# A change to a kernel

A Trainium2 kernel in raw Bass. Each change is traced through the code before it is run; then its result is given, and at the end why.

## The inputs

From the reference program:

~~~python
kernel_name = 'mk_hybrid_d1_jaxref_r4_ea9ce1'
~~~

The reference program's inputs, by name, type and shape:

~~~text
L0_attn_a_x: float32 [4, 1024, 512]
L0_attn_a_in_proj_w: float32 [2192, 512]
L0_attn_a_conv_w: float32 [1152, 4]
L0_attn_a_conv_b: float32 [1152]
L0_attn_a_dt_bias: float32 [16]
L0_attn_a_A_log: float32 [16]
L0_attn_a_D: float32 [16]
L0_attn_a_norm_w: float32 [1024]
L0_attn_a_out_proj_w: float32 [512, 1024]
L0_attn_b_in_proj_w: float32 [512, 2368]
L0_attn_b_conv_w: float32 [1280, 4]
L0_attn_b_conv_b: float32 [1280]
L0_attn_b_A_log: float32 [64]
L0_attn_b_D: float32 [64]
L0_attn_b_dt_bias: float32 [64]
L0_attn_b_norm_w: float32 [1024]
L0_attn_b_out_proj_w: float32 [1024, 512]
L0_ffn_in_gamma: float32 [512]
L0_ffn_in_beta: float32 [512]
L0_ffn_agg_w: float32 [512, 512]
L0_ffn_agg_b: float32 [512]
L0_ffn_pn_gamma: float32 [512]
L0_ffn_pn_beta: float32 [512]
L0_ffn_d1_w: float32 [512, 2048]
L0_ffn_d1_b: float32 [2048]
L0_ffn_d2_w: float32 [2048, 512]
L0_ffn_d2_b: float32 [512]
L0_ffn_bc_w: float32 [512, 512]
L0_ffn_bc_b: float32 [512]
L0_ffn_gate_w: float32 [512, 512]
L0_ffn_gate_b: float32 [512]
L0_ffn_out_gamma: float32 [512]
L0_ffn_out_beta: float32 [512]
~~~

## The kernel

This version passes the check below. Parts that the changes do not touch are left out, as marked.

~~~python
from contextlib import ExitStack
import concourse.bass as bass
from concourse import mybir
F32 = mybir.dt.float32
F32R = mybir.dt.float32r
BF16 = mybir.dt.bfloat16
ALU = mybir.AluOpType
ACT = mybir.ActivationFunctionType
P = 128
DM = 512
KD = DM // P
E = 1024
KE = E // P
BATCH, SEQ = 4, 1024
TOK = BATCH * SEQ
SUP = 256
NSUP = TOK // SUP
SUP_PER_BATCH = SEQ // SUP
# ... lines 19 to 23 left out
FREE = 2
EXP_LN_TABLE = "natural_log_exp_and_others"
STORED = 16
class Signals:
# ... lines 28 to 33 left out
    def clear(self, eng):
        for s in self.named.values():
            eng.sem_clear(s)
# ... lines 37 to 46 left out
class Mixer:
    def __init__(self, tag, heads, head_dim, state, eps, gate_scale, conv_scale, gate_first):
# ... lines 49 to 55 left out
        self.blocks = [(E + b * P, P) for b in range(KE + 2 * state // P)]
# ... lines 57 to 62 left out
def build_constants(nc, ctx, ffn):
# ... lines 64 to 90 left out
    with nc.Block() as block:
# ... lines 92 to 102 left out
        def _(pool):
# ... lines 104 to 132 left out
            c["steps"] = k[0]
        @block.vector
        def _(dve):
            dve.wait_ge(made, c["steps"])
# ... lines 137 to 148 left out
def mixer_phase(nc, sig, before, cfg, c, first_mixer, psum, x_src, x_dst, w):
    H, HP, N, NS = cfg.H, cfg.HP, cfg.N, cfg.slots
    NB = len(cfg.blocks)
    NSET, R, ND = cfg.sets, cfg.rows, cfg.copies
    FOLD = 2 * N == P
# ... lines 154 to 160 left out
    with ctx:
# ... lines 162 to 178 left out
        xnT = sb("xnT", [P, KD, SUP])
        pre = sb("pre", [P, NB, HALO + SUP])
        cv = sb("cv", [P, NB, SUP])
        xs = sb("xs", [P, KE, SUP])
        bcs = sb("bcs", [P, 2, SUP])
        z_raw = sb("z_raw", [P, KE, SUP])
        zs = sb("zs", [P, KE, SUP])
# ... lines 186 to 225 left out
        raw_ready = sig("raw_ready")
        nabs_ready = sig("nabs_ready")
        sp_ready = sig("sp_ready")
        tap_ready = sig("tap_ready")
        conv_done = sig("conv_done")
        halo_done = sig("halo_done")
        z_ready = sig("z_ready")
        silu_done = sig("silu_done")
        zs_done = sig("zs_done")
        xt_ready = sig("xt_ready")
        bt_ready = sig("bt_ready")
        aa_ready = sig("aa_ready")
        xdt_done = sig("xdt_done")
        cs3_ready = sig("cs3_ready")
        hilo_ready = sig("hilo_ready")
        gt_ready = sig("gt_ready")
        l_side_ready = sig("l_side_ready")
        rhs_ready = [sig("rhs0_ready"), sig("rhs1_ready")]
        lhs_ready = sig("lhs_ready")
        e3_ready = sig("e3_ready")
        kcol_ready = sig("kcol_ready")
        kept = sig("kept")
        folded = sig("folded")
        y1_ready = sig("y1_ready")
        skip_done = sig("skip_done")
        y1x_ready = sig("y1x_ready")
        xw_ready = sig("xw_ready")
        dec_done = sig("dec_done")
        state_ready = sig("state_ready")
        seg_full = sig("seg_full")
        exp_done = sig("exp_done")
        m_ready = sig("m_ready")
        ydiag_done = sig("ydiag_done")
        y1_added = sig("y1_added")
        yz_done = sig("yz_done")
        sq_done = sig("sq_done")
        rs_ready = sig("rs_ready")
        rv_ready = sig("rv_ready")
        r1_ready = sig("r1_ready")
        out_done = sig("out_done")
        def spread(names, slots):
            return [names[len(names) * s // slots:len(names) * (s + 1) // slots] for s in range(slots)]
        blocks = [f"blk{b}" for b in range(NB)]
        fill0, fill1 = spread(["dt"] + blocks, NS), spread(["z1", "z2"], NS)
        b_and_g = ["BG"] if FOLD else ["BT", "GT"]
# ... lines 271 to 277 stand in the diff
            for p in range(NP):
                steps += fill0[2 * p] if nxt else []
                steps += [f"seg0.{p + 1}"] if p + 1 < NP else []
                steps += fill0[2 * p + 1] if nxt else []
# ... lines 282 to 289 stand in the diff
                steps += fill1[2 * p + 1] if nxt else []
                if p + 1 == NP:
                    steps += (["small0"] if nxt else []) + state_steps(1)
                if p == 0:
                    steps += ["ident1"]
                steps += [f"ydiag1.{2 * p}", f"ydiag1.{2 * p + 1}"]
            return steps
        def unit_bank(p, k):
# ... lines 298 to 308 stand in the diff
        assert len(loop_uses) % 2 == 0
        assert first_uses[-2:] == loop_uses[-2:] == (["small0"] + state_steps(1))[-2:]
        class Section:
            def __init__(self, uses, base, parity, i, n, ln, before):
                self.uses, self.base, self.parity = uses, base, parity
                self.i, self.n, self.ln, self.before = i, n, ln, before
            def full(self, name):
                return self.base + self.uses.index(name) + 1
            def bank(self, name):
                return work[(self.parity + self.uses.index(name)) % 2]
        FIRST = len(pro_steps)
        LOOP = FIRST + len(first_uses)
        LAST = LOOP + (NSUP - 2) * len(loop_uses)
        def prologue():
            return Section(pro_steps, 0, 0, None, 0, 1, None)
        def first():
            return Section(first_uses, FIRST, FIRST % 2, 0, 1, 2, (pro_steps[-2:], None, 0))
        def body(r):
            return Section(loop_uses, r * len(loop_uses) + LOOP, LOOP % 2, r + 1, r + 2, r + 3,
                           (loop_uses[-2:], r, r + 1))
        def last_but_one():
            sec = body(NSUP - 3)
            sec.ln = None
            return sec
        def last():
            return Section(last_uses, LAST, LOOP % 2, NSUP - 1, None, None, (loop_uses[-2:], NSUP - 2, NSUP - 1))
        def epilogue():
            return Section(epi_steps, LAST + len(last_uses), (LOOP + len(last_uses)) % 2, NSUP, None, None,
                           (last_uses[-2:], NSUP - 1, None))
        def freed(eng, name, i, n):
            if name[:3] == "xnT":
                eng.wait_ge(xnT_ready, FREE + n * 2 + int(name[3]) + 1)
            elif name == "dt":
# ... lines 342 to 351 stand in the diff
                eng.wait_ge(bt_ready, FREE + i + 1)
            elif name == "BG":
                eng.wait_ge(bt_ready, FREE + i + 1)
                eng.wait_ge(gt_ready, i + 1)
            elif name == "sums":
                eng.wait_ge(cs3_ready, n + 1)
            elif name == "GT":
                eng.wait_ge(gt_ready, i + 1)
            elif name == "small0":
                eng.wait_ge(hilo_ready, FREE + n * 2 + 1)
            elif name == "small1":
                eng.wait_ge(hilo_ready, FREE + i * 2 + 2)
            elif name[:4] == "yoff":
                eng.wait_ge(y1_ready, FREE + i * 4 + 2 * int(name[4]) + "ab".index(name[5]) + 1)
            elif name[:5] == "state":
                eng.wait_ge(state_ready, FREE + i * 4 + 2 * int(name[5]) + (2 if FOLD else "ab".index(name[6]) + 1))
            elif name in ("rs0", "prs"):
                eng.wait_ge(rs_ready, FREE + i * 2 + (name == "rs0"))
            elif name in ("rt0", "prt"):
                eng.wait_ge(rv_ready, FREE + i * 2 + (name == "rt0"))
            elif name in ("out0", "pout"):
                eng.wait_ge(out_done, FREE + i * 2 + (name == "out0"))
            else:
                raise ValueError(name)
        with nc.Block() as block:
            @block.sync
            def _(sp):
                for s in stored:
                    sp.sem_inc(s, STORED)
                sp.dma_start(x_in[:], xs_src[0]).then_inc(x_loaded, 16)
                w_cols = w["in_proj"].rearrange("(t p) n -> p t n", p=P)
                sp.dma_start(w_in[:, :, E:], w_cols[:, :, E:]).then_inc(xbc_loaded, 16)
                sp.dma_start(w_in[:, :, 0:E], w_cols[:, :, 0:E]).then_inc(z_loaded, 16)
                sp.dma_start(w_out[:], w["out_proj"].rearrange("(k p) n -> p k n", p=P)).then_inc(out_loaded, 16)
                if first_mixer:
                    for b in range(4):
                        for q in range(4):
                            sp.dma_start(c["masks"][32 * q:32 * q + 32, b], c["masked_bf"][32 * b:32 * b + 32]
                                         ).then_inc(c["masks_loaded"], 16)
                def load_x(m):
                    sp.wait_ge(xn_ready, FREE + 2 * m)
                    sp.dma_start(x_in[:], xs_src[m]).then_inc(x_loaded, 16)
                def load_res(i, j):
                    sp.wait_ge(stored[j], STORED + 16 * i)
# ... lines 396 to 399 left out
                def step(i, m, prev, nxt):
                    if m is not None:
                        load_x(m)
                    if prev is not None:
                        store(prev, 1)
                    load_res(i, 1)
                    store(i, 0)
                    if nxt is not None:
                        load_res(nxt, 0)
                load_x(1)
                load_res(0, 0)
                before.clear(sp)
                step(0, 2, None, 1)
                with sp.Fori(0, NSUP - 3) as r:
                    step(r + 1, r + 3, r, r + 2)
                step(NSUP - 2, None, NSUP - 3, NSUP - 1)
                step(NSUP - 1, None, NSUP - 2, None)
                store(NSUP - 1, 1)
                for s in stored:
                    sp.wait_ge(s, STORED + 16 * NSUP)
            @block.tensor
            def _(pe):
                def project(dst, col, m):
                    for k in range(KD):
                        mm = nc.tensor.matmul(dst, w_in[:, k, col:col + m], xnT[:, k, :],
                                              start=(k == 0), stop=(k == KD - 1))
                    return mm
                def b_times_c(bank):
                    for j in range(2):
                        mm = nc.tensor.matmul(bank[:, GCOL + j * P:GCOL + (j + 1) * P], bcs[0:N, 0, j * P:(j + 1) * P],
                                              bcs[0:N, 1, j * P:(j + 1) * P], start=True, stop=True)
                    return mm
                def use(name, sec):
                    i, n = sec.i, sec.n
                    idx = sec.uses.index(name)
                    if idx >= 2:
                        freed(pe, sec.uses[idx - 2], i, n)
                    elif sec.before:
                        names, bi, bn = sec.before
                        freed(pe, names[idx], bi, bn)
                    bank = sec.bank(name)
                    if name[:3] == "xnT":
                        j = int(name[3])
                        pe.wait_ge(xn_ready, FREE + 2 * n + j + 1)
                        for k in range(KD):
                            mm = nc.tensor.transpose(bank[:, k * P:(k + 1) * P], xn[:, j, k * P:(k + 1) * P], ident[:])
                    elif name == "dt":
                        pe.wait_ge(xnT_ready, FREE + 2 * n + 2)
                        for j in range(2):
                            for k in range(KD):
                                mm = nc.tensor.matmul(bank[:, j * H:(j + 1) * H], xnT[:, k, j * P:(j + 1) * P],
                                                      w_in[:, k, cfg.dt_col:cfg.dt_col + H],
                                                      start=(k == 0), stop=(k == KD - 1))
                    elif name[:3] == "blk":
# ... lines 454 to 462 stand in the diff
                        for q in range(4):
                            mm = nc.tensor.transpose(bank[:, q * P:(q + 1) * P],
                                                     xs[:, half * 4 + q, j * P:(j + 1) * P], ident[:])
                    elif name in ("BT", "BG"):
                        pe.wait_ge(silu_done, FREE + 2 * i + 2)
                        for j in range(2):
                            mm = nc.tensor.matmul(bank[:, j * N:(j + 1) * N], bcs[0:N, 0, j * P:(j + 1) * P],
                                                  ident[0:N, 0:N], start=True, stop=True)
                        if name == "BG":
                            mm = b_times_c(bank)
                    elif name == "sums":
                        pe.wait_ge(aa_ready, n + 1)
                        for k, tri in enumerate((tri_le, tri_gt, ones)):
                            mm = nc.tensor.matmul(bank[:, k * 2 * H:(k + 1) * 2 * H], tri[:],
                                                  aa[:, 0, :, :, 0, :].rearrange("p j g e -> p (j g) e"),
                                                  start=True, stop=True)
                    elif name == "GT":
                        pe.wait_ge(silu_done, FREE + 2 * i + 2)
                        mm = b_times_c(bank)
                    elif name[:5] == "small":
                        j = int(name[5])
                        if j == 0:
                            pe.wait_ge(aa_ready, n + 1)
                        for k in range(NSET):
                            for d in range(ND):
                                mm = nc.tensor.matmul(bank[d * P // ND:(d + 1) * P // ND, k * P:(k + 1) * P],
                                                      aa[:, d, j, 4 * k:min(NS, 4 * k + 4)].rearrange(
                                                          "p g a e -> p (g a e)"), tri_le[:], start=True, stop=True)
                    elif name[:4] == "yoff":
                        j, q = int(name[4]), "ab".index(name[5])
                        pe.wait_ge(state_ready, FREE + 2 * (2 * i + j))
                        if FOLD:
                            c_half = bcs[N:P, 0, j * P:(j + 1) * P] if q else bcs[0:N, 1, j * P:(j + 1) * P]
                            mm = nc.tensor.matmul(bank[:, :], c_half, state[q * N:(q + 1) * N, :], start=True, stop=True)
                        else:
                            mm = nc.tensor.matmul(bank[:, :], bcs[0:N, 1, j * P:(j + 1) * P],
                                                  state[0:N, q * 512:(q + 1) * 512], start=True, stop=True)
                    elif name[:5] == "state":
                        j = int(name[5])
                        pe.wait_ge(xw_ready, FREE + 2 * i + j + 1)
                        if FOLD:
                            for q in range(2):
                                mm = nc.tensor.matmul(bank[q * N:(q + 1) * N, :], bt[:, j, :],
                                                      xw[:, q * 512:(q + 1) * 512], start=True, stop=True)
                        else:
                            q = "ab".index(name[6])
                            mm = nc.tensor.matmul(bank[0:N, :], bt[:, j, :], xw[:, q * 512:(q + 1) * 512],
                                                  start=True, stop=True)
                    elif name in ("rs0", "prs"):
                        pe.wait_ge(sq_done, FREE + 2 * (2 * i + (name == "rs0")))
                        for b in range(KE):
                            q = b % 4
                            mm = nc.tensor.matmul(bank[32 * q:32 * q + 32, 0:P], ones[:, 0:32], sq[:, b, :],
                                                  start=(b < 4), stop=(b >= 4))
                    elif name in ("rt0", "prt"):
                        pe.wait_ge(rs_ready, FREE + 2 * i + (name == "rt0"))
                        mm = nc.tensor.matmul(bank[:, 0:1], rs[:], c["quad_row"][:], start=True, stop=True)
                    else:
                        pe.wait_ge(yz_done, FREE + 2 * (2 * i + (name == "out0")))
                        for k in range(KE):
                            mm = nc.tensor.matmul(bank[:, :], yz[:, k, :], w_out[:, k, :],
                                                  start=(k == 0), stop=(k == KE - 1))
                    mm.then_inc(work_full, 1)
                def seg_unit(tile, p):
# ... lines 527 to 529 left out
                    for k in range(4):
                        slot, half, r = unit_bank(p, k)
                        nc.tensor.matmul(seg[k // 2][:, (k % 2) * 512:(k % 2 + 1) * 512], c["lhs"][r:r + 32, p // 2, :],
                                         c["rhs"][p // 2][r:r + 32, 4 * half:4 * half + 4, :].rearrange("p h l -> p (h l)"),
# ... lines 534 to 540 left out
                                                  start=False, stop=True, skip_group_check=True)
                            if b == 0 and k % 2 == 1:
                                mm.then_inc(seg_full, 1)
                def ydiag_slot(tile, j, s):
                    pe.wait_ge(m_ready, FREE + tile * NS + s + 1)
                    if PADDED:
                        for e in range(2):
                            slot, odd, _ = unit_bank(s // 2, 2 * (s % 2) + e)
                            for q in range(4):
                                mm = nc.tensor.matmul(ybank[32 * q:32 * q + 32, slot * P:(slot + 1) * P],
                                                      xdt[:, j, 4 * slot + q, 16 * odd:16 * odd + 32],
                                                      decay[:, slot_buffer(j, s), 4 * e + q, :],
                                                      start=False, stop=True, skip_group_check=True)
                    else:
                        for b in range(4):
                            for q in range(2):
                                mm = nc.tensor.matmul(ybank[64 * q:64 * q + 64, (4 * s + b) * P:(4 * s + b + 1) * P],
                                                      xdt[:, j, 8 * s + 2 * b + q, :],
                                                      decay[:, slot_buffer(j, s), 4 * q + b, :],
                                                      start=False, stop=True, skip_group_check=True)
                    mm.then_inc(ydiag_done, 1)
                def ident_add(tile):
                    pe.wait_ge(y1x_ready, FREE + tile + 1)
                    pe.wait_ge(yz_done, FREE + 2 * tile)
                    if not cfg.gate_first:
                        pe.wait_ge(sq_done, FREE + 2 * tile)
                    for b in range(KE):
                        mm = nc.tensor.matmul(ybank[:, b * P:(b + 1) * P], y1[:, b * P:(b + 1) * P], ident[:],
                                              start=(b % 4 == 0), stop=False, is_transpose=True,
                                              skip_group_check=True)
                    mm.then_inc(y1_added, 1)
                def run(sec, steps):
                    for name in steps:
                        if is_use(name):
                            use(name, sec)
                        elif name[:5] == "ident":
                            ident_add(2 * sec.i + int(name[5]))
                        else:
                            kind, s = name.split(".")
                            j = int(kind[-1])
                            if kind[:3] == "seg":
                                seg_unit(2 * sec.i + j, int(s))
                            else:
                                if s == "0":
                                    pe.wait_ge(xdt_done, FREE + 2 * sec.i + j + 1)
# ... lines 586 to 594 stand in the diff
                with pe.Fori(0, NSUP - 3) as r:
                    run(body(r), schedule(True, True))
                run(last_but_one(), schedule(True, True))
                run(last(), schedule(True, False))
                run(epilogue(), epi_steps)
            @block.scalar
            def _(act):
                steps = Steps()
                def link(ins):
                    ins.then_inc(a_chain, 1)
                    act.wait_ge(a_chain, steps.next())
                def xnT_copy(sec, j):
                    act.wait_ge(work_full, sec.full(f"xnT{j}"))
                    nc.scalar.copy(xnT[:, :, j * P:(j + 1) * P],
                                   sec.bank(f"xnT{j}")[:, :].rearrange("p (k t) -> p k t", k=KD)
                                   ).then_inc(xnT_ready, 1)
                def softplus(sec):
                    act.wait_ge(nabs_ready, sec.n + 1)
                    link(nc.scalar.activation(sp_e[:], sp_e[:], ACT.Exp))
                    nc.scalar.activation(sp_e[:], sp_e[:], ACT.Ln, bias=1.0).then_inc(sp_ready, 1)
                def block_copy(sec, b):
                    m = cfg.blocks[b][1]
                    act.wait_ge(work_full, sec.full(f"blk{b}"))
                    if b == 0:
                        act.wait_ge(halo_done, FREE + sec.n)
                    bank = sec.bank(f"blk{b}")
                    nc.scalar.copy(pre[0:m, b, HALO:], bank[0:m, 0:SUP])
# ... lines 622 to 631 stand in the diff
                    act.wait_ge(xt_ready, FREE + 4 * n)
                    nc.scalar.activation(xs[:], cv[:, 0:KE, :], ACT.Silu).then_inc(silu_done, 1)
                    act.wait_ge(y1_ready, FREE + 4 * n)
                    if FOLD:
                        nc.scalar.activation(bcs[:, 0, :], cv[:, KE, :], ACT.Silu)
                        nc.scalar.activation(bcs[0:N, 1, :], cv[N:P, KE, :], ACT.Silu).then_inc(silu_done, 1)
                    else:
                        nc.scalar.activation(bcs[:], cv[:, KE:NB, :], ACT.Silu).then_inc(silu_done, 1)
                def gate_silu(i):
                    act.wait_ge(yz_done, FREE + 4 * i)
                    nc.scalar.activation(zs[:], z_raw[:], ACT.Silu, scale=cfg.gate_scale
                                         ).then_inc(zs_done, 1)
                    nc.scalar.preload_act_table_set(EXP_LN_TABLE)
                def xt_copy(sec, k):
                    j, half = divmod(k, 2)
                    act.wait_ge(work_full, sec.full(f"xT{k}"))
                    if k == 0:
                        act.wait_ge(skip_done, FREE + 2 * sec.i)
                        act.wait_ge(xdt_done, FREE + 2 * sec.i)
                    nc.scalar.copy(xt[:, j, half * 512:(half + 1) * 512], sec.bank(f"xT{k}")[:, :]
                                   ).then_inc(xt_ready, 1)
                def bt_copy(sec):
                    act.wait_ge(work_full, sec.full(b_and_g[0]))
                    act.wait_ge(state_ready, FREE + 4 * sec.i)
                    nc.scalar.copy(bt[:].rearrange("p j n -> p (j n)"), sec.bank(b_and_g[0])[:, 0:2 * N]
                                   ).then_inc(bt_ready, 1)
                def sums_exp(i):
                    act.wait_ge(cs3_ready, i + 1)
                    act.wait_ge(dec_done, FREE + 2 * i)
                    act.wait_ge(y1_ready, FREE + 4 * i)
                    nc.scalar.activation(e3[:], cs3[:], ACT.Exp).then_inc(e3_ready, 1)
                def slot_exp(sec, j, s):
                    tile = 2 * sec.i + j
                    act.wait_ge(seg_full, tile * NS + s + 1)
                    act.wait_ge(ydiag_done, FREE + 2 + tile * NS + s - 3)
                    nc.scalar.activation(decay[:, slot_buffer(j, s)].rearrange("p h l -> p (h l)"),
                                         seg[s % 2][:, :], ACT.Exp).then_inc(exp_done, 1)
                def square(tile):
                    for half in range(2):
                        cols = slice(half * 4, half * 4 + 4)
                        act.wait_ge(yz_done, FREE + 2 * tile + half + 1)
                        if half == 0:
                            act.wait_ge(rs_ready, FREE + tile)
                        src = yz[:, cols, :] if cfg.gate_first else \
                            ybank[:, half * 512:(half + 1) * 512].rearrange("p (b t) -> p b t", b=4)
                        nc.scalar.activation(sq[:, cols, :], src, ACT.Square).then_inc(sq_done, 1)
                def out_rsqrt(tile):
                    act.wait_ge(rv_ready, FREE + tile + 1)
                    act.wait_ge(out_done, FREE + tile)
                    link(nc.scalar.activation(rr[:], rv[:], ACT.Ln))
                    nc.scalar.activation(rr[:], rr[:], ACT.Exp, scale=-0.5).then_inc(r1_ready, 1)
                def fills(sec, names):
                    for name in names:
                        if name == "dt":
                            softplus(sec)
                        elif name[0] == "z":
                            z_copy(sec, name)
                        else:
# ... lines 690 to 696 stand in the diff
                    for k in range(4):
                        xt_copy(sec, k)
# ... lines 699 to 704 stand in the diff
                        out_rsqrt(2 * i - 1)
                    slot_exp(sec, 0, 1)
                    for p in range(NP):
                        if nxt:
                            fills(sec, fill0[2 * p])
                        if p + 1 < NP:
                            slot_exp(sec, 0, 2 * p + 2)
                            slot_exp(sec, 0, 2 * p + 3)
                        if nxt:
# ... lines 714 to 721 stand in the diff
                        if nxt:
                            fills(sec, fill1[2 * p])
                        if p + 1 < NP:
                            slot_exp(sec, 1, 2 * p + 2)
                            slot_exp(sec, 1, 2 * p + 3)
                        if nxt:
                            fills(sec, fill1[2 * p + 1])
                    if nxt:
                        sums_exp(sec.n)
                        silus(sec)
                for s in (xnT_ready, tap_ready, z_ready, silu_done, xt_ready, bt_ready, exp_done, sq_done, e3_ready):
                    act.sem_inc(s, FREE)
                with nc.allow_non_contiguous_dma(reason="small vectors"):
                    for dst, name in ((dt_bias, "dt_bias"), (a_log, "A_log"), (d_skip, "D")):
                        act.dma_start(dst[:], w[name].rearrange("(a h) -> a h", a=1).to_broadcast([P, H])
                                      ).then_inc(small_loaded, 16)
                    act.dma_start(conv_w[:], w["conv_w"].rearrange("(b p) t -> p b t", p=P)).then_inc(small_loaded, 16)
                    act.dma_start(conv_b[:], w["conv_b"].rearrange("(b p) -> p b", p=P)).then_inc(small_loaded, 16)
                    act.dma_start(norm_w[:], w["norm_w"].rearrange("(k p) -> p k", p=P)).then_inc(small_loaded, 16)
                nc.scalar.preload_act_table_set(EXP_LN_TABLE)
                sec = prologue()
                act.wait_ge(setup_v, 1)
                nc.scalar.activation(a_low[:], a_low[:], ACT.Exp)
                nc.scalar.activation(a_high[:], a_high[:], ACT.Exp).then_inc(setup_a, 1)
                act.wait_ge(conv_scaled, 1)
                xnT_copy(sec, 0)
                xnT_copy(sec, 1)
# ... lines 749 to 756 stand in the diff
                per = 3
                base = steps.section(0)
                with act.Fori(0, NSUP - 3) as r:
                    steps.section(r * per + base)
                    supertile(body(r), True, True)
                    assert steps.n == per, steps.n
                steps.section((NSUP - 3) * per + base)
                supertile(last_but_one(), True, True)
                supertile(last(), True, False)
                square(2 * NSUP - 1)
                out_rsqrt(2 * NSUP - 1)
            @block.vector
            def _(dve):
                steps = Steps()
                def link(ins):
                    ins.then_inc(v_chain, 1)
                    dve.wait_ge(v_chain, steps.next())
                def norm_stats(n):
                    dve.wait_ge(x_loaded, 16 * n + 16)
                    nc.vector.bn_stats(stats[:, 0, :], x_in[:, 0, :])
                    link(nc.vector.bn_stats(stats[:, 1, :], x_in[:, 1, :]))
                    nc.vector.memset(carrier[:], 0.0)
                    nc.vector.bn_aggr(mv[:, 0, :], stats[:, 0, :])
                    link(nc.vector.bn_aggr(mv[:, 1, :], stats[:, 1, :]))
                    nc.vector.tensor_scalar(ln_v[:], mv[:, :, 1], LN_EPS, None, ALU.add).then_inc(var_ready, 1)
                def norm_apply(n):
                    dve.wait_ge(r0_ready, n + 1)
                    dve.wait_ge(xnT_ready, FREE + 2 * n)
                    for j in range(2):
                        nc.vector.tensor_scalar(xn[:, j, :], x_in[:, j, :], mv[:, j, 0:1], ln_r[:, j:j + 1],
                                                ALU.subtract, ALU.mult).then_inc(xn_ready, 1)
                def dt_raw(sec):
                    dve.wait_ge(work_full, sec.full("dt"))
                    nc.vector.tensor_tensor(raw[:], sec.bank("dt")[:, 0:2 * H].rearrange("p (j h) -> p j h", j=2),
                                            dt_bias[:].unsqueeze(1).to_broadcast([P, 2, H]), ALU.add
                                            ).then_inc(raw_ready, 1)
                    dve.wait_ge(raw_ready, FREE + sec.n + 1)
                    nc.vector.scalar_tensor_tensor(out=sp_e[:], in0=raw[:], scalar=-1.0, in1=raw[:],
                                                   op0=ALU.mult, op1=ALU.min).then_inc(nabs_ready, 1)
                def dt_finish(sec):
                    dve.wait_ge(sp_ready, sec.n + 1)
                    link(nc.vector.scalar_tensor_tensor(out=dt[:], in0=raw[:], scalar=0.0, in1=sp_e[:],
                                                        op0=ALU.max, op1=ALU.add))
                    link(nc.vector.tensor_tensor(a_step[:], dt[:], a_low[:].unsqueeze(1).to_broadcast([P, 2, H]),
# ... lines 801 to 804 left out
                def conv_blocks(sec, group):
                    dve.wait_ge(tap_ready, FREE + sec.n * NB + group[-1] + 1)
                    for t in range(HALO):
                        for b in group:
                            m = cfg.blocks[b][1]
                            ins = nc.vector.scalar_tensor_tensor(
                                out=cv[0:m, b, :], in0=pre[0:m, b, t:t + SUP], scalar=conv_w[0:m, b, t:t + 1],
# ... lines 812 to 814 left out
                            else:
                                ins.then_inc(v_chain, 1)
                                taps_count = steps.next()
                        if t < HALO - 1:
                            dve.wait_ge(v_chain, taps_count)
                def halo(sec):
# ... lines 821 to 823 left out
                    nc.vector.tensor_scalar(pre[:, :, 0:HALO], pre[:, :, SUP:SUP + HALO], k, None, ALU.mult
# ... lines 825 to 858 left out
                def sums(sec):
                    dve.wait_ge(work_full, sec.full("sums"))
                    dve.wait_ge(e3_ready, FREE + sec.n)
                    nc.vector.tensor_copy(cs3[:].rearrange("p a j h -> p (a j h)"), sec.bank("sums")[:, 0:6 * H]
                                          ).then_inc(cs3_ready, 1)
                def masked_gt(sec):
                    dve.wait_ge(work_full, sec.full(b_and_g[-1]))
# ... lines 866 to 868 left out
                    nc.vector.tensor_tensor(gt[:], sec.bank(b_and_g[-1])[:, GCOL:GCOL + 2 * P].rearrange("p (j l) -> p j l", j=2),
                                            tri_le[:].unsqueeze(1).to_broadcast([P, 2, P]), ALU.mult
                                            ).then_inc(gt_ready, 1)
                def small_sums(sec, j):
                    dve.wait_ge(work_full, sec.full(f"small{j}"))
                    sums_of = sec.bank(f"small{j}")[0:R, 0:NSET * P]
# ... lines 875 to 891 left out
                def from_state(sec, j):
                    tile = 2 * sec.i + j
                    for q in range(2):
                        name = f"yoff{j}" + "ab"[q]
# ... lines 896 to 902 left out
                        nc.vector.tensor_tensor(y1[:, q * 512:(q + 1) * 512].rearrange("p (h q) -> p h q", h=hh),
                                                sec.bank(name)[:, :].rearrange("p (h q) -> p h q", h=hh),
# ... lines 905 to 914 left out
                def state_add(sec, j):
                    tile = 2 * sec.i + j
                    dve.wait_ge(dec_done, FREE + tile + 1)
                    if FOLD:
                        dve.wait_ge(work_full, sec.full(f"state{j}"))
                        nc.vector.tensor_tensor(state[:], state[:], sec.bank(f"state{j}")[:, :], ALU.add
                                                ).then_inc(state_ready, 2)
                        return
                    for q in range(2):
                        name = f"state{j}" + "ab"[q]
                        dve.wait_ge(work_full, sec.full(name))
                        half = state[0:N, q * 512:(q + 1) * 512]
                        nc.vector.tensor_tensor(half, half, sec.bank(name)[0:N, :], ALU.add
                                                ).then_inc(state_ready, 1)
                def gate(sec, j):
# ... lines 930 to 932 left out
                    for half in range(2):
                        dve.wait_ge(ydiag_done, FREE + 2 + tile * NS + (half + 1) * (NS // 2))
                        cols = slice(half * 4, half * 4 + 4)
                        nc.vector.tensor_tensor(yz[:, cols, :],
                                                ybank[:, half * 512:(half + 1) * 512].rearrange("p (b t) -> p b t", b=4),
                                                zs[:, cols, j * P:(j + 1) * P], ALU.mult).then_inc(yz_done, 1)
                def square_sums(sec, name):
                    dve.wait_ge(work_full, sec.full(name))
                    nc.vector.tensor_copy(rs[:], sec.bank(name)[:, 0:P]).then_inc(rs_ready, 1)
                def rms_var(sec, name):
                    dve.wait_ge(work_full, sec.full(name))
                    nc.vector.tensor_scalar(rv[:], sec.bank(name)[:, 0:1], 1.0 / E, cfg.eps, ALU.mult, ALU.add
# ... lines 945 to 948 left out
                def out_add(sec, name, i, j):
                    dve.wait_ge(res_loaded[j], 16 * i + 16)
                    dve.wait_ge(work_full, sec.full(name))
                    nc.vector.scalar_tensor_tensor(out=x_res[:, j, :], in0=sec.bank(name)[:, :], scalar=rr[:],
                                                   in1=x_res[:, j, :], op0=ALU.mult, op1=ALU.add
                                                   ).then_inc(out_done, 1)
                def supertile(sec, prev, nxt):
                    i = sec.i
                    masked_gt(sec)
                    if prev:
                        square_sums(sec, "prs")
                    from_state(sec, 0)
                    if prev:
                        rms_var(sec, "prt")
                    make_xdt(sec, 0)
                    slot_mult(sec, 0, 0)
                    if prev:
# ... lines 966 to 968 left out
                    if prev:
                        out_add(sec, "pout", i - 1, 1)
                    small_sums(sec, 1)
                    for p in range(NP):
                        for g in (2 * p, 2 * p + 1):
                            if nxt and "dt" in fill0[g]:
                                dt_raw(sec)
                                dt_finish(sec)
                            blks = [int(name[3:]) for name in fill0[g] if name != "dt"] if nxt else []
# ... lines 978 to 984 left out
                            elif g % 2 == 0:
# ... lines 986 to 989 left out
                    square_sums(sec, "rs0")
                    from_state(sec, 1)
                    rms_var(sec, "rt0")
# ... lines 993 to 995 left out
                    out_add(sec, "out0", i, 0)
                    if nxt:
# ... lines 998 to 1008 left out
                    if nxt:
                        sums(sec)
# ... lines 1011 to 1013 left out
                    if nxt:
# ... lines 1015 to 1018 left out
                sec = prologue()
# ... lines 1020 to 1045 left out
                sums(sec)
# ... lines 1047 to 1053 left out
                base = steps.section(0)
                per = 2 + 3 + 3 + 2 + 2 * NB + 4
                with dve.Fori(0, NSUP - 3) as r:
                    steps.section(r * per + base)
                    supertile(body(r), True, True)
                    assert steps.n == per, (steps.n, per)
                steps.section((NSUP - 3) * per + base)
# ... lines 1061 to 1063 left out
                square_sums(sec, "prs")
                rms_var(sec, "prt")
                out_scale(2 * NSUP - 1)
                out_add(sec, "pout", NSUP - 1, 1)
# ... lines 1068 to 1138 left out
def ffn_phase(nc, sig, before, tag, c, psum, x_src, x_dst, w):
# ... lines 1140 to 1145 left out
    GT = NT * P
# ... lines 1147 to 1158 left out
    with ctx:
# ... lines 1160 to 1218 left out
        with nc.Block() as block:
            @block.sync
            def _(sp):
                def load_x(n):
                    sp.dma_start(x_in[n % 2][:], src_t[n]).then_inc(x_loaded[n % 2], 16)
                def load_res(n):
                    if n >= 2:
                        sp.wait_ge(stored[n % 2], 16 * (n // 2))
                    elif n == 1:
# ... lines 1228 to 1254 left out
            def _(pe):
# ... lines 1256 to 1274 left out
                def beside(step, place):
                    if 1 <= step < AHEAD:
                        for t in TILES.get(place, ()):
                            prepare(step, t)
                    for _ in range(PRODUCTS[step][PLACES.index(place)]):
# ... lines 1280 to 1367 left out
            def _(act):
# ... lines 1369 to 1378 left out
                def x1T_copy(n, t):
# ... lines 1380 to 1382 left out
                    nc.scalar.copy(x1T[n][:, :, t * P:(t + 1) * P], work[t % 2][:, :].rearrange("p (k q) -> p k q", k=KD)
# ... lines 1384 to 1390 left out
                def keep_logits(step, places):
                    first = sum(map(sum, PRODUCTS[:step])) + sum(PRODUCTS[step][:PLACES.index(places[0])])
                    past = first + sum(PRODUCTS[step][PLACES.index(x)] for x in places)
# ... lines 1394 to 1438 left out
            def _(dve):
# ... lines 1440 to 1446 left out
                def over_b(vec, blocks=KD):
                    return vec[:].unsqueeze(2).to_broadcast([P, blocks, BATCH])
# ... lines 1449 to 1624 left out
def build(nc, out, **a):
# ... lines 1626 to 1634 left out
    with ExitStack() as ctx:
# ... lines 1636 to 1643 left out
        for k, stage in enumerate(STAGES):
# ... lines 1645 to 1647 left out
            elif stage == "B":
# ... lines 1649 to 1671 left out
~~~

## The check

Each version is built for the chip and then run in the instruction-level simulator with its race detector on. The run must end, and the outputs must be finite and agree with the reference within bounds. A version can fail by a data race, a semaphore race, a deadlock, NaN or inf, wrong values, a read of memory that it has not written, or a refusal by the build. The simulator fills memory that was never written with NaN and refuses most reads of bytes that still belong to an earlier tile.

## Change 1, to the kernel above

~~~diff
--- before.py
+++ after.py
@@ -271,7 +271,7 @@
         def state_steps(j):
             return [f"state{j}"] if FOLD else [f"state{j}a", f"state{j}b"]
         def head(prev, nxt):
-            return (["zz"] + (["xnT0", "xnT1"] if nxt else []) + ["xT0", "xT1", "xT2", "xT3"] + b_and_g + ["seg0.0"]
+            return (["zza"] + (["xnT0", "xnT1"] if nxt else []) + ["xT0", "xT1", "xT2", "xT3"] + b_and_g + ["seg0.0", "zzb"]
                     + (["prs"] if prev else []) + ["yoff0a", "yoff0b"] + (["prt", "pout"] if prev else []) + ["small1"])
         def schedule(prev, nxt):
             steps = head(prev, nxt)
@@ -282,8 +282,8 @@
                 if p == 0:
                     steps += ["ident0"]
                 steps += [f"ydiag0.{2 * p}", f"ydiag0.{2 * p + 1}"]
-            steps += (["z0"] if nxt else []) + state_steps(0)
-            steps += ["seg1.0", "rs0", "yoff1a", "yoff1b", "rt0", "out0"]
+            steps += (["z0a"] if nxt else []) + state_steps(0)
+            steps += ["seg1.0"] + (["z0b"] if nxt else []) + ["rs0", "yoff1a", "yoff1b", "rt0", "out0"]
             for p in range(NP):
                 steps += fill1[2 * p] if nxt else []
                 steps += [f"seg1.{p + 1}"] if p + 1 < NP else (["sums"] if nxt else [])
@@ -298,11 +298,13 @@
             if ND > 1:
                 return k // 2, k % 2, 32 * (2 * (k % 2) + k // 2)
             return 4 * (p // 2) + k, p % 2, 32 * k
+        Z_ORDER = ["z0a", "z0b", "z1", "z2", "zza", "zzb"]
+        Z_BLOCKS = {"z0a": (0,), "z0b": (1,), "z1": (2, 3), "z2": (4, 5), "zza": (6,), "zzb": (7,)}
         def slot_buffer(j, s):
             return (j * NS + s) % DECAYS
         def is_use(step):
             return not step.startswith(("seg", "ydiag", "ident"))
-        pro_steps = ["xnT0", "xnT1", "dt"] + blocks + ["z0", "z1", "z2", "sums", "small0"]
+        pro_steps = ["xnT0", "xnT1", "dt"] + blocks + ["z0a", "z0b", "z1", "z2", "sums", "small0"]
         epi_steps = ["prs", "prt", "pout"]
         first_uses, loop_uses, last_uses = ([s for s in schedule(*a) if is_use(s)]
                                             for a in ((False, True), (True, True), (True, False)))
@@ -342,10 +344,10 @@
                 eng.wait_ge(raw_ready, FREE + n + 1)
             elif name[:3] == "blk":
                 eng.wait_ge(tap_ready, FREE + n * NB + int(name[3:]) + 1)
-            elif name == "zz":
-                eng.wait_ge(z_ready, FREE + i * 4 + 4)
+            elif name[:2] == "zz":
+                eng.wait_ge(z_ready, FREE + i * 6 + 5 + "ab".index(name[2]))
             elif name[0] == "z":
-                eng.wait_ge(z_ready, FREE + n * 4 + int(name[1]) + 1)
+                eng.wait_ge(z_ready, FREE + n * 6 + Z_ORDER.index(name) + 1)
             elif name[:2] == "xT":
                 eng.wait_ge(xt_ready, FREE + i * 4 + int(name[2]) + 1)
             elif name == "BT":
@@ -454,9 +456,8 @@
                         col, m = cfg.blocks[int(name[3:])]
                         mm = project(bank[0:m, 0:SUP], col, m)
                     elif name[0] == "z":
-                        k = 3 if name == "zz" else int(name[1])
-                        for half in range(2):
-                            mm = project(bank[:, half * SUP:(half + 1) * SUP], (2 * k + half) * P, P)
+                        for place, b in enumerate(Z_BLOCKS[name]):
+                            mm = project(bank[:, place * SUP:(place + 1) * SUP], b * P, P)
                     elif name[:2] == "xT":
                         j, half = divmod(int(name[2]), 2)
                         pe.wait_ge(silu_done, FREE + 2 * i + 1)
@@ -586,9 +587,9 @@
                                 ydiag_slot(2 * sec.i + j, j, int(s))
                 pe.sem_inc(ydiag_done, FREE + 2)
                 pe.wait_ge(xbc_loaded, 16)
-                run(prologue(), pro_steps[:-5])
+                run(prologue(), pro_steps[:-6])
                 pe.wait_ge(z_loaded, 16)
-                run(prologue(), pro_steps[-5:])
+                run(prologue(), pro_steps[-6:])
                 pe.wait_ge(w_out_ready, 1)
                 pe.wait_ge(c["masks_loaded"], 16 * 16)
                 run(first(), schedule(False, True))
@@ -622,10 +623,11 @@
                     nc.scalar.activation(cv[0:m, b, :], bank[0:m, 0:SUP], ACT.Identity, bias=conv_b[0:m, b:b + 1],
                                          scale=conv_w[0:m, b, TAPS - 1:TAPS]).then_inc(tap_ready, 1)
                 def z_copy(sec, name):
-                    k = 3 if name == "zz" else int(name[1])
+                    got = Z_BLOCKS[name]
                     act.wait_ge(work_full, sec.full(name))
-                    nc.scalar.copy(z_raw[:, 2 * k:2 * k + 2, :],
-                                   sec.bank(name)[:, :].rearrange("p (b t) -> p b t", b=2)).then_inc(z_ready, 1)
+                    nc.scalar.copy(z_raw[:, got[0]:got[-1] + 1, :],
+                                   sec.bank(name)[:, 0:len(got) * SUP].rearrange("p (b t) -> p b t", t=SUP)
+                                   ).then_inc(z_ready, 1)
                 def silus(sec):
                     n = sec.n
                     act.wait_ge(conv_done, FREE + (n + 1) * NB)
@@ -690,7 +692,7 @@
                             block_copy(sec, int(name[3:]))
                 def supertile(sec, prev, nxt):
                     i = sec.i
-                    z_copy(sec, "zz")
+                    z_copy(sec, "zza")
                     if nxt:
                         xnT_copy(sec, 0)
                         xnT_copy(sec, 1)
@@ -699,6 +701,7 @@
                     bt_copy(sec)
                     if prev:
                         square(2 * i - 1)
+                    z_copy(sec, "zzb")
                     gate_silu(i)
                     slot_exp(sec, 0, 0)
                     if prev:
@@ -714,8 +717,10 @@
                             fills(sec, fill0[2 * p + 1])
                     square(2 * i)
                     if nxt:
-                        z_copy(sec, "z0")
+                        z_copy(sec, "z0a")
                     slot_exp(sec, 1, 0)
+                    if nxt:
+                        z_copy(sec, "z0b")
                     slot_exp(sec, 1, 1)
                     out_rsqrt(2 * i)
                     for p in range(NP):
@@ -749,8 +754,8 @@
                 softplus(sec)
                 for b in range(NB):
                     block_copy(sec, b)
-                for k in range(3):
-                    z_copy(sec, f"z{k}")
+                for name in Z_ORDER[:4]:
+                    z_copy(sec, name)
                 sums_exp(0)
                 silus(sec)
                 supertile(first(), False, True)
~~~

### Trace

1. Hunks in order.
 - `head`: `zz` becomes `zza` in front and `zzb` after `seg0.0`. This touches the two work banks and the order of `work_full`.
 - `schedule`: `z0` becomes `z0a` before `state_steps(0)` and `z0b` after `seg1.0`.
 - `Z_ORDER`, `Z_BLOCKS`, `pro_steps`: six pieces over eight z blocks.
 - `freed`: `z_ready` counts six per supertile.
 - PE `use`: projects the blocks in `Z_BLOCKS[name]`, reading `xnT` and `w_in`.
 - PE prologue: the split moves from -5 to -6.
 - ACT `z_copy`: writes a slice of `z_raw` and increments `z_ready`.
 - ACT `supertile`: `zza` first, `zzb` between `square` and `gate_silu`, `z0a` and `z0b` around `slot_exp(sec, 1, 0)`.
 - ACT prologue: copies `Z_ORDER[:4]`.

2. Shapes. Pieces cover 0, 1, (2,3), (4,5), 6, 7, which is all KE = 8 blocks. A one-block piece writes `bank[:, 0:256]` and a two-block piece writes 512 fp32, one 2 KiB bank. The copy reads `0:len(got) * SUP` as `(b t)` with t=256 and b equal to 1 or 2. `z_raw[:, 7:8, :]` has the same shape. Legal.

3. Counts of `z_ready`, seeded with FREE = 2. Prologue n=0: z0a gives 3, z0b 4, z1 5, z2 6. First supertile i=0: zza gives 7 and zzb 8; `FREE + i * 6 + 5` is 7 and +6 is 8. Then n=1: z0a gives 9, and `2 + 6 + 0 + 1` is 9. At i=8, zzb asks 2+48+6 = 56, and n=9 begins at 57. Last i=15: zza asks 97, zzb 98. All agree.

4. Bank parity. The loop gains two uses, so `len(loop_uses) % 2 == 0` is kept. The first list also gains two and the last list gains one (`zzb`). `epilogue` computes its parity from `len(last_uses)`, and `LAST` from `len(loop_uses)`. The tails of the lists, checked by the second assert, are untouched. The prologue tail is z0a, z0b, z1, z2, sums, small0, six names, so `[:-6]` ends at the last block and z work still follows `z_loaded`. Closed.

5. Does the new order deadlock at `zzb`? For FOLD the uses are xT3, BG, zzb, prs, yoff0a. `zzb` waits for `xT3` to be freed, which ACT does earlier. `prs` now waits for BG (`bt_ready`, `gt_ready`); ACT runs `bt_copy` before `square`, and DVE runs `masked_gt(sec)` before `square_sums(sec, "prs")`. `yoff0a` waits for zzb, which ACT copies after `square(2*i-1)`; that square needs `rs_ready` of the earlier tile only. Without FOLD, `zzb` waits for BT and `prs` for GT, with the same producers. No cycle.

6. Does it deadlock at `z0b`? With FOLD `z0b` waits for `z0a`, and ACT copies that before `slot_exp(sec, 1, 0)`. That exp needs `seg1.0`, issued before `z0b`. `rs0` now waits for the state0 bank, so `state_add(sec, 0)` must precede `square_sums(sec, "rs0")` on DVE; the call itself is left out. The next printed DVE line is `from_state(sec, 1)`, whose `yoff1a` waits `state_ready >= FREE + 2*(2i+1)`. The passing version could only end if state_add(0) came before that pair. Closed.

7. What does `zzb` multiply? `project` reads `xnT[:, k, :]`, and `xnT` is one buffer `[P, KD, SUP]`. In `head`, with nxt true, the order is zza, xnT0, xnT1, ..., zzb. `xnT_copy` on ACT overwrites both 128-token halves with supertile n = i+1. For i=0, zza reads supertile 0, then ACT writes supertile 1, and zzb computes block 7 from supertile 1. `gate_silu(0)` then gates supertile 0 with another supertile's z in channels 896 to 1023. The same happens for i = 1 to 14; only i = 15, with no xnT steps, is right. The access is ordered: zzb waits for xT3 to be freed, and ACT increments `xt_ready` after both xnT copies. So this is a wrong-value fault, not a race on `xnT`. It is certain.

8. Is `zzb` complete before `gate_silu` reads it? ACT now has `z_copy(sec, "zzb")`, writing `z_raw[:, 7:8, :]` and incrementing `z_ready`, followed by `act.wait_ge(yz_done, FREE + 4 * i)` and `nc.scalar.activation(zs[:], z_raw[:], ACT.Silu, ...)`. The wait for i=0 is `yz_done >= 2`, a count below any gate of this tile. For i=1 it is 6, and `square(1)` has already waited for `FREE + 2*1 + 2 = 6`. DVE's gate of the previous tile does not depend on the zzb copy, so this wait says nothing about it.

9. Could another wait order them? In the older order the zz copy raised `z_ready`, PE waited for that before xnT1, and ACT waited for xnT1's `work_full`; that chain proved the copy complete. After the change the first PE use behind `z_ready` 8 is `yoff0b` (first) or `yoff0a` (loop), and ACT waits on neither before `gate_silu`. No ACT wait lies on the path.

10. Does ACT's queue order suffice? The strict FIFO gives issue order. On the Vector engine the Trainium skill's page "VectorE: DVE Perf Modes" reports stale same-engine reads without a semaphore, says the same of a ScalarE accumulator output used as the next operand, and says the vendor's compiler treats a same-engine read-after-write as needing a semaphore. The kernel agrees: `softplus` wraps its Exp in `link` before the Ln on `sp_e`, `out_rsqrt` does so for `rr`, and DVE waits for its own `raw_ready` after writing `raw`. The zzb write and Silu read overlap on 256 columns with no such wait. A race detector has an unordered write and read here, in the first supertile.

11. The other pieces. z0a, z0b, z1, z2 and zza are read by `gate_silu` only after later `work_full` waits that go through PE's `freed` on them. The overwriting of `z_raw` by z0a of n comes after `gate_silu(i)`, `slot_exp` and square(2i). The latter waits on `yz_done` of tile 2i, whose gate reads `zs`, so the Silu is expected to be done; the gate's own wait for `zs_done` is among left-out lines. Closed as far as printed.

12. Weighing. Two faults are certain: the unordered ACT write and read of `z_raw` block 7 (steps 8 to 10), and the `xnT` operand of zzb, which already holds the next supertile (step 7). The race is met while the first supertile runs; the wrong values show only when outputs are compared. The forecast is a data race on `z_raw`, with wrong values behind it if the detector let same-engine pairs pass.

Verdict before the run: it fails with a data race (chance of passing: 2 in 100).

### Result

The version failed with a data race.

~~~text
RaceCondition: Single-core race (core 0)
READ(a_z_raw) without proper synchronization with prior op WRITE(a_z_raw) which is Activation instruction #59, but this READ is only synchronized with Activation instructions through #57.
Prior Instruction I-1747 : ACT TensorCopy wait:S[m_work_full]>=27 out=[dt.float32@a_z_raw_set+1792:[[2048, 128], [1, 256]]] in=[dt.float32@work0_set:[[512, 128], [1, 256]]]  update:S[m_z_ready]++1
Current Instruction I-1749 : ACT Activation wait:S[m_yz_done]>=2 out=[dt.float32@a_zs_set:[[2048, 128], [1, 2048]]] in=[dt.float32@a_z_raw_set:[[2048, 128], [1, 2048]], 0, 1, 0] func=ActivationFunctionType.Silu  update:S[m_zs_done]++1
~~~

## Trying a fix

Steps 8 to 10 found this race: ACT's `zzb` copy (`work_full` 27) writes `z_raw+1792`; `gate_silu` reads it behind only `yz_done` 2. Step 7's fault stands too. `zzb` must precede `xnT0` on PE and ACT; a wait alone would keep the wrong `xnT`.

~~~diff
--- before.py
+++ after.py
@@ -272,5 +272,5 @@
             return [f"state{j}"] if FOLD else [f"state{j}a", f"state{j}b"]
         def head(prev, nxt):
-            return (["zza"] + (["xnT0", "xnT1"] if nxt else []) + ["xT0", "xT1", "xT2", "xT3"] + b_and_g + ["seg0.0", "zzb"]
+            return (["zza", "zzb"] + (["xnT0", "xnT1"] if nxt else []) + ["xT0", "xT1", "xT2", "xT3"] + b_and_g + ["seg0.0"]
                     + (["prs"] if prev else []) + ["yoff0a", "yoff0b"] + (["prt", "pout"] if prev else []) + ["small1"])
         def schedule(prev, nxt):
@@ -694,4 +694,5 @@
                     i = sec.i
                     z_copy(sec, "zza")
+                    z_copy(sec, "zzb")
                     if nxt:
                         xnT_copy(sec, 0)
@@ -702,5 +703,4 @@
                     if prev:
                         square(2 * i - 1)
-                    z_copy(sec, "zzb")
                     gate_silu(i)
                     slot_exp(sec, 0, 0)
~~~

PE now waits for the `zzb` copy before `xnT1`, or `xT1` in the last supertile, and ACT waits for that step's `work_full` before `gate_silu`. Both projections precede the `xnT` copies. The use count, the bank parity and the six `z_ready` increments stay as they are. The new risk is `z0b`: `yoff1a` waits for a copy behind `slot_exp(sec, 1, 0)`, which looks free of a cycle, though left-out DVE lines leave some doubt. Chance of passing: 88 in 100.

The patched version passed the check.

The run confirms that the race is gone and no other fault shows; the patched version was not run on a chip. The patch cures both orders, the copy before the Silu and both `zz` projections before the `xnT` copies, though no run tested the second alone. It gives up the late place of `zzb`, while both splits and the move of `z0b` stay. The forecast's doubt about `z0b` rested on left-out DVE lines; the run ended.

## Why change 1 failed

The rule that decides the case is that an engine's own earlier write needs a wait or an explicit drain before it is read. It comes from the message, and the kernel's `link` follows it. Before the change, PE waited in `freed` for the `zz` copy before `xnT1`, or before `xT1` in the last supertile, and ACT waited for that use's `work_full` before `gate_silu`.

The second fault, in `xnT`, follows from the code and was never shown by a run. Its rule is that a projection has to come before the copy that overwrites its operand with the next supertile; a semaphore placed after that copy orders the access but keeps the wrong values.

Whether the chip would read stale bytes in `z_raw` is open. The Trainium skill's page "VectorE: DVE Perf Modes" reports stale ScalarE reads for an accumulator output used as the next `scale`. The case here is different: a plain output is read as a tensor, and the written columns are the last ones read.

The trace in hindsight. The forecast of a data race was right, and steps 8 to 10 decided it. Step 5 is false in "that square needs `rs_ready` of the earlier tile only": `square` also waits for `yz_done` at `FREE + 2 * tile + half + 1`. Its finding of no cycle is not upset by that. Step 6 leaned on left-out DVE lines, and step 11 on the left-out `zs_done` wait.

The patched version lacks step 7's fault: its `head` puts `zzb` before `xnT0` and `xnT1`, and ACT waits for `work_full` of `xnT0`, which counts `zzb` too, before it writes `xnT`.

To carry over. When a copy is split or moved next to its reader on the same engine, find the wait that proved the old copy complete and check that it, or another wait that proves the same, still lies between them. Check too that the moved matmul still reads its input buffer before the next tile overwrites it.
